# A change to a kernel

A Trainium2 kernel in raw Bass. Each change is traced through the code before it is run; then its result is given, and at the end why.

## The inputs

From the reference program:

~~~python
kernel_name = 'mk_adaln_ffn_d1_seqx_r4_66b874'
~~~

The reference program's inputs, by name, type and shape:

~~~text
x: float32 [4, 512, 512]
cond_2048: float32 [4, 512]
L0_cond_W_emb: float32 [512, 1024]
L0_cond_b_emb: float32 [1024]
L0_cond_g_norm: float32 [512]
L0_cond_W_qkv: float32 [512, 1536]
L0_cond_g_q: float32 [32]
L0_cond_g_k: float32 [32]
L0_cond_W_out: float32 [512, 512]
L0_ffn_ln1_w: float32 [512]
L0_ffn_ln2_w: float32 [512]
L0_ffn_kv_d_w: float32 [512, 128]
L0_ffn_q_d_w: float32 [512, 128]
L0_ffn_k_u_w: float32 [128, 256]
L0_ffn_v_u_w: float32 [128, 512]
L0_ffn_q_u_w: float32 [128, 256]
L0_ffn_rope_k_w: float32 [512, 256]
L0_ffn_rope_q_w: float32 [128, 256]
L0_ffn_o_w: float32 [512, 512]
L0_ffn_sh_gate: float32 [512, 256]
L0_ffn_sh_up: float32 [512, 256]
L0_ffn_sh_down: float32 [256, 512]
L0_ffn_r_gate: float32 [7, 512, 256]
L0_ffn_r_up: float32 [7, 512, 256]
L0_ffn_r_down: float32 [7, 256, 512]
L0_ffn_router_w: float32 [512, 7]
L0_ffn_router_b: float32 [7]
~~~

## The kernel

This version passes the check below. Parts that the changes do not touch are left out, as marked.

~~~python
from contextlib import ExitStack
import math
import numpy as np
import concourse.bass as bass
from concourse import mybir
F32 = mybir.dt.float32
F32R = mybir.dt.float32r
I32 = mybir.dt.int32
ALU = mybir.AluOpType
ACT = mybir.ActivationFunctionType
AX = mybir.AxisListType
P = 128
B, S, D = 4, 512, 512
NT, NC = S // P, D // P
H, DH = 16, 32
# ... lines 16 to 20 left out
HPG, NG = P // DH, H * DH // P
# ... lines 22 to 26 left out
XSTACK = 3 * DH
NSTK = 8
VW = DH + 1
NPR = H // 2
HALF = P // 2
OW = HALF + VW
STEPS_P = 2 * NT
NB = 2 * B
STEPS_H = H * NT
# ... lines 36 to 39 left out
GROUP = 4
NX = 2 * GROUP
def phase(k):
    return 1 if k < B else 2
def normalize(j):
    return ([("square", j, t) for t in range(NT)], [("norm", j, n) for n in range(4)], [("scale", j, t) for t in range(NT)])
def before_heads(j):
    keys = [key for part in normalize(j) for key in part] + [("x", j, c) for c in range(NC)]
    square, norm, scale = normalize(j + 1)
    for n in range(2 * NT):
        keys += [("qk", j, n)] + ([("hsum", j, n - 1)] if n else [])
        keys += {2: square, 5: norm, 6: scale}.get(n, [])
# ... lines 52 to 57 stand in the diff
        for m, key in zip(steps, keys):
            at.setdefault(m, []).append(key)
# ... lines 60 to 68 stand in the diff
            put((43, 43, 44, 44), each("norm2", i, 4))
            put((47, 47, 49, 49), each("scale2", i, NT))
            put((51, 52, 54, 55), each("x2", i, NC))
            put((59, 62), each("router", i, 2))
    if k == 0:
        put((12, 13, 15, 16), each("x", j, NC))
# ... lines 75 to 93 left out
    if after < NB:
        square, norm, scale = normalize(after)
        if phase(j) == 1:
            put((40, 41, 42, 43) if k == 0 else (24, 25, 28, 29), square)
            put((44, 45, 46, 47), norm)
            put((51, 52, 53, 54), scale)
        else:
            put((14, 16, 20, 22), square)
# ... lines 102 to 109 stand in the diff
        put(range(57, 64), [("w2", n) for n in range(7)])
    if k == B:
        put(range(59, 63), [("wo2", n) for n in range(4)])
    if k == NB - 1:
        put((16,), [("upto", k)])
        put(range(50, 50 + NC + NI), [("ws", n) for n in range(NC + NI)])
    return at
FIRST = before_heads(0)
BESIDE = [beside_heads(k) for k in range(NB)]
LAST = NB - 1
AFTER = [("back", LAST, NPR - 1), ("turn_o", LAST, NC - 1)] + [("out", LAST, t) for t in range(NT)]
AFTER += [("square2", LAST, t) for t in range(NT)] + [("x2", LAST, c) for c in range(NC)] + [("router", LAST, n) for n in range(2)]
# ... lines 122 to 128 stand in the diff
def loads_at(m):
    if m % STEPS_P:
        return ()
    q = m // STEPS_P + 3
    return (q // NPR, q % NPR),
# ... lines 134 to 137 left out
for M_ in range(NSTEPS):
    IN_ORDER += [("max", max_turn(M_))] if max_turn(M_) else []
    IN_ORDER += BESIDE[M_ // STEPS_H].get(M_ % STEPS_H, [])
IN_ORDER += AFTER
def numbered(kinds):
    return {key: n for n, key in enumerate(x for x in IN_ORDER if kinds(x))}
# ... lines 144 to 149 stand in the diff
NTILES = NSHARED + NROUTED
ROUTED = range(NSHARED, NTILES)
SPARE = P
def to_second(r):
# ... lines 154 to 158 left out
SMALL_AT, TILES_AT, TILES_SIZE = 1152, 8160, 24576
WEIGHTS_AT, SBUF_END = TILES_AT + TILES_SIZE, 229344
class Ring:
    def __init__(self, name, sem, banks, no=None):
# ... lines 163 to 167 left out
    def bank(self, m):
        return self.banks[self.item(m) % self.n]
# ... lines 170 to 173 left out
    def wait_full(self, eng, m):
        m = self.item(m)
        eng.wait_ge(self.full[m % self.n], m // self.n + 1)
    def wait_read(self, eng, m):
        m = self.item(m)
        eng.wait_ge(self.free[m % self.n], m // self.n + 1)
    def filled(self, ins, m):
        ins.then_inc(self.full[self.item(m) % self.n], 1)
    def cleared(self, ins, m):
        ins.then_inc(self.free[self.item(m) % self.n], 1)
def build(nc, x_d, cond_d, wemb_d, bemb_d, gnorm_d, wqkv_d, gq_d, gk_d, wout_d, ln1_d, ln2_d, kvd_d,
          qd_d, ku_d, vu_d, qu_d, rk_d, rq_d, ow_d, gate_d, up_d, down_d, rw_d, rb_d, cos_d, sin_d,
          out_d):
    dram = lambda name, shape: nc.dram_tensor(name, shape, F32, kind="Internal").ap()
    x1_s = dram("x1_s", (B, P, NT, D))
    acc_s = dram("acc_s", (B * S + SPARE, D))
    acc2_s = dram("acc2_s", (B * S + SPARE, D))
# ... lines 191 to 196 stand in the diff
        at = lambda name, where, shape, dt=F32: nc.alloc_sbuf_tensor_at(name, shape, dt, offset=where)
        class Strip:
            def __init__(self, where):
                self.where = where
            def __call__(self, name, shape, dt=F32):
                t = at(name, self.where, shape, dt)
                self.where += -(-math.prod(shape[1:]) * 4 // 32) * 32
                return t
        small = Strip(SMALL_AT)
        ident, identr = small("ident", [P, P]), small("identr", [P, P], F32R)
        below = small("below", [P, P])
        causal = small("causal", [P, S])
        vcol = small("vcol", [P, 38])
        logits = small("logits", [P, B * NT, NE])
        mask = small("mask", [P, P], F32R)
        modall = small("modall", [P, B, 2 * NC])
        gqk = small("gqk", [P, 1])
# ... lines 214 to 220 stand in the diff
        w_of = small("weight_of_slot", [P, NROUTED])
        expert_of = small("expert_of_tile", [P, NROUTED], I32)
        assert small.where <= TILES_AT
        heads_ = Strip(TILES_AT)
# ... lines 225 to 248 left out
        assert second.where <= first.where
        rest = Strip(first.where)
        split = rest("split", [P, 4, S], F32R)
        probs = rest("probs", [P, NX, S])
        vals = [rest(f"vals{n}", [P, NT, H, VW]) for n in range(2)]
# ... lines 254 to 261 stand in the diff
        junk = rest("junk", [P, S])
        ssh = rest("ssh", [P, NT, 2 * H])
        rope = rest("rope", [P, 2, NT, RD])
        rwt = yt[:, 0, 0:NC * NE].rearrange("p (c e) -> p c e", e=NE)
        vrow = junk[:, 0:P]
        wemb = at("w_emb", rest.where - 4 * (2 * NT * RD + NT * 2 * H + S + 2 * NC * S), [P, NC, 2 * D])
# ... lines 268 to 281 left out
        work.where = last_.where - ew_size * 2 * NR + 4 * 2 * NT * P
# ... lines 283 to 303 left out
        rw_ok, rw_hi, rw_lo = (sem(f"router_weights_{x}") for x in ("scaled", "hi", "lo"))
# ... lines 305 to 315 left out
        hsq, hsum = sem("head_squares"), sem("head_square_sums")
        h_sc = sem("heads_scaled")
        rot_in, rot, rot_add = sem("rotary_inputs"), sem("rotary_terms"), sem("rotary_added")
# ... lines 319 to 324 stand in the diff
        ring = Ring("ring", sem, (0, 1), RING_NO)
        sq = Ring("scores", sem, (2, 3, 6))
        sk = Ring("scoresT", sem, (4, 5))
        o = Ring("pv", sem, (7,))
        es_ld, es_hi, es_lo = (sem(f"shared_{x}") for x in ("loaded", "hi", "lo"))
# ... lines 330 to 351 left out
        side = psum[:, 0, :]
# ... lines 353 to 363 left out
        def wait_stack(eng, p):
            eng.wait_ge(stack_ld[p % 4], 96 * (p // 4 + (1 if p % 4 else 2)))
        FIRST_PARTS, FIRST_SIDE = {"k": {0: 2, 1: 2, 2: 3}, "q": {0: 0, 1: 1, 2: 0}}, {"k": 1, "q": 0}
        block = ctx.enter_context(nc.Block())
        @block.sync
        def _(sp):
            def split_no(j, g):
                return NG * j + g + 1
            def store_k(j, g):
                ring.wait_read(sp, ("turn", j, g, "k"))
                if j:
                    for a in range(2):
                        wait_stack(sp, NPR * (j - 1) + 2 * g + a)
                sp.dma_start(split_s[g][:, 2:4], split[:, 2:4, :].bitcast(F32)).then_inc(k_st, 16)
            def store_q(j, g):
                if j < B:
                    sp.wait_ge(v_lo, VALUE_NO["turn", j, g, "q"] + 1)
                else:
                    ring.wait_read(sp, ("turn", j, g, "q"))
                sp.dma_start(split_s[g][:, 0:2], split[:, 0:2, :].bitcast(F32)).then_inc(q_st, 16)
            def load_pair(k, q):
                p = NPR * k + q
# ... lines 386 to 392 stand in the diff
                        sp.dma_start(stack[DH * role:DH * role + DH, 1 - n, at_:at_ + 2, :].bitcast(F32),
                                     src[:, c, heads, :]).then_inc(stack_ld[p % 4], 16)
            def place_first(c):
                for role in FIRST_PARTS[c]:
                    sp.dma_start(stack[DH * role:DH * role + DH, FIRST_SIDE[c], 0, :].bitcast(F32),
                                 split[0:DH, FIRST_PARTS[c][role], :].bitcast(F32)).then_inc(stack_ld[0], 16)
            def place_rows(p):
                ring.wait_read(sp, ("max", p))
# ... lines 401 to 406 stand in the diff
                if j < B:
                    src = x_d[j].rearrange("(t p) n -> p t n", p=P)
                else:
                    src = x1_s[j - B]
                    sp.wait_ge(y1_st, 16 * (j - B + 1))
                sp.dma_start(xt[:, :, :], src).then_inc(x_ld, 16)
# ... lines 413 to 432 left out
            for row, rows, src in ((16, 8, bemb_d), (24, 4, gnorm_d), (28, 4, ln1_d)):
                sp.dma_start(vrow[row:row + rows, :], src.rearrange("(c p) -> c p", p=P)).then_inc(v_ld, 16)
            for row, src in ((32, gq_d), (33, gk_d)):
                sp.dma_start(vrow[row:row + 1, :].rearrange("a (h d) -> a h d", d=DH),
                             src.rearrange("(a d) -> a d", a=1).unsqueeze(1).broadcast_to([1, HPG, DH])).then_inc(v_ld, 16)
# ... lines 438 to 446 left out
            sp.dma_start(rb[:, 0:NR], rb_d.rearrange("(a e) -> a e", a=1).broadcast_to([P, NR])).then_inc(v2_ld, 16)
            sp.dma_start(o1_raw[:, :, :], wout_d.rearrange("(c p) n -> p c n", p=P)).then_inc(o1_ld, 16)
            sp.wait_ge(c_ok, CONSTANTS)
            for t_ in (acc_s, acc2_s, x2_s):
                sp.dma_start(t_[B * S:, :], oh[:, 0, :].bitcast(F32)).then_inc(spare_set, 16)
# ... lines 452 to 460 left out
                load_pair(0, q)
            for k in range(NB):
                i, j = k - 1, k + 1
# ... lines 464 to 469 stand in the diff
                    for next_, q in loads_at(m):
                        if k + next_ < NB and (k or m):
                            load_pair(k + next_, q)
                    if i >= B and m == 14:
                        load_residuals(i)
                    if m == (22 if k == 0 else 6) and k + 2 < NB:
# ... lines 476 to 482 left out
                    if k == B - 2 and m == 46:
                        ring.wait_full(sp, ("v", B - 1, NT - 1))
                        fc = lambda w: w.rearrange("(c p) n -> p c n", p=P)
                        for to, width, src in ((0, 128, kvd_d), (128, 128, qd_d), (256, 256, rk_d)):
                            sp.dma_start(w2_raw[:, 0:2048].rearrange("p (c n) -> p c n", c=NC)[:, :, to:to + width],
                                         fc(src)).then_inc(w2_ld, 16)
                        for to, width, src in ((W2_KU, 256, ku_d), (W2_Q, 256, qu_d), (W2_Q + 256, 256, rq_d),
                                               (W2_VU, 512, vu_d)):
                            sp.dma_start(w2_raw[:, to:to + width], src).then_inc(w2_ld, 16)
                    if k == B and m == 54:
                        ring.wait_full(sp, ("out", B - 1, NT - 1))
                        sp.dma_start(o2_raw[:, :, :], ow_d.rearrange("(c p) n -> p c n", p=P)).then_inc(o2_ld, 16)
                        sp.dma_start(ln2row[:, :], ln2_d.rearrange("(a n) -> a n", a=1).broadcast_to([P, D])).then_inc(o2_ld, 16)
                    if k == NB - 1 and m == 38:
                        ring.wait_full(sp, ("v", LAST, NT - 1))
                        for to, src in ((0, gate_d), (INNER, up_d)):
                            sp.dma_start(es_raw[:, 0:NC, to:to + INNER],
                                         src[0].rearrange("(c p) i -> p c i", p=P)).then_inc(es_ld, 16)
# ... lines 501 to 509 left out
            def load_expert(e):
                for at_, src in ((0, gate_d), (INNER, up_d)):
                    sp.dma_start(ew_raw[e][:, 0:NC, at_:at_ + INNER],
                                 src[1 + e].rearrange("(c p) i -> p c i", p=P)).then_inc(er_ld[e], 16)
# ... lines 514 to 521 left out
            ring.wait_full(sp, ("out", LAST, NT - 1))
# ... lines 523 to 559 left out
        def _(pe):
# ... lines 561 to 569 left out
            def turn(key, src):
                ring.wait_free(pe, key)
                for t in range(NT):
                    last = nc.tensor.transpose(psum[:, ring.bank(key), t * P:(t + 1) * P], src(t), ident[:, :])
                ring.filled(last, key)
# ... lines 575 to 595 left out
            def beside(key):
# ... lines 597 to 631 left out
                elif kind == "turn":
# ... lines 633 to 638 left out
                    turn(key, lambda t: qk[:, t, col:col + P])
                elif kind == "back":
                    p, = at_
                    o.wait_read(pe, NPR * j + p)
# ... lines 643 to 660 stand in the diff
                            pe.wait_ge(o2_lo, NC)
                    wo, wl_ = (o1h, o1l) if j < B else (o2h, o2l)
                    product(key, o_tokens(t), [(wo[:, c, :], wl_[:, c, :]) for c in range(NC)])
                elif kind == "x2":
# ... lines 665 to 668 left out
                elif kind == "upto":
                    pe.wait_ge(ones_ok, 1)
                    ring.wait_free(pe, key)
                    bank = ring.bank(key)
                    nc.tensor.matmul(psum[:, bank, 0:P], ones[:, :], below[:, :], start=True, stop=True)
                    ring.filled(nc.tensor.matmul(psum[:, bank, P:P + 1], below[:, :], ones[:, 0:1], start=True, stop=True), key)
                elif kind == "router":
                    if at_[0] == 0:
# ... lines 677 to 681 left out
                        last = three(psum[0:NE, ring.bank(key), :], [(rwh[:, c, :], rwl[:, c, :]) for c in range(NC)], chans())
                    else:
                        ring.wait_read(pe, ("router", j, 0))
                        ring.wait_free(pe, key)
                        for t in range(NT):
                            last = nc.tensor.transpose(psum[:, ring.bank(key), t * NE:(t + 1) * NE],
# ... lines 688 to 699 stand in the diff
                key = ("max", p)
                ring.wait_free(pe, key)
                for m in (STEPS_P - 2, STEPS_P - 1):
# ... lines 703 to 709 stand in the diff
                sk.wait_free(pe, M)
# ... lines 711 to 725 stand in the diff
                    for n in (NT - 2, NT - 1):
# ... lines 727 to 733 stand in the diff
            nc.tensor.transpose(psum[:, 2, 0:34], vrow[0:34, :], ident[0:34, 0:34]).then_inc(vT, 1)
            pe.wait_ge(step, 1)
            pe.wait_ge(wemb_ld, 32)
            for m in range(2 * NC):
# ... lines 738 to 818 left out
            def down(i):
# ... lines 820 to 823 left out
                else:
                    o.wait_read(pe, NB * NPR - 1)
# ... lines 826 to 879 left out
        def _(act):
            def copy(out, src):
                return nc.scalar.activation(out, src, ACT.Copy)
# ... lines 883 to 885 left out
            def hi_of(key, out):
                copy(out, bank_of(key)).then_inc(hi_ok, 1)
            def hi_of_value(key, out):
                n = VALUE_NO[key]
                act.wait_ge(v_ok, n + 1)
                copy(out, vs[:, n % 2, :]).then_inc(v_hi, 1)
            def beside(key):
# ... lines 893 to 925 left out
                elif kind == "qk":
# ... lines 927 to 930 left out
                    else:
                        bank = bank_of(key)
                        copy(qk[:, t, c * D:(c + 1) * D].rearrange("p (h d) -> p h d", d=DH)[:, :, 0:RD],
                             bank[:, 0:H * RD].rearrange("p (h d) -> p h d", d=RD)).then_inc(qk_ok, 1)
# ... lines 935 to 938 left out
                elif kind == "v":
                    t, = at_
                    if j >= 2:
                        act.wait_ge(pv_mm, STEPS_H * (j - 1))
                    ring.cleared(copy(vals[j % 2][:, t, :, 0:DH], bank_of(key).rearrange("p (h d) -> p h d", d=DH)), key)
                elif kind == "turn":
# ... lines 945 to 947 left out
                    if NG * j + g:
                        act.wait_ge({"k": k_st, "q": q_st}[c], 16 * (NG * j + g))
                    if c == "q" and j < B:
# ... lines 951 to 975 stand in the diff
                    act.wait_ge(o1_id, n + 1)
                    copy(o1h[:, n, :], o1_raw[:, n, :]).then_inc(o1_hi, 1)
                elif kind == "w2":
# ... lines 979 to 983 left out
                    copy(w2h[:, at_:at_ + width], w2_raw[:, at_:at_ + width]).then_inc(w2_hi, 1)
                elif kind == "wo2":
                    act.wait_ge(o2_ld, 32)
                    copy(o2h[:, n, :], o2_raw[:, n, :]).then_inc(o2_hi, 1)
                else:
                    act.wait_ge(es_ld, 48)
                    copy(esh[:, n, :], es_raw[:, n, :]).then_inc(es_hi, 1)
# ... lines 991 to 994 left out
            copy(identr[:, :], ident[:, :]).then_inc(r_ok, 1)
            copy(mask[:, :], vs[:, 0, 0:P]).then_inc(r_ok, 1)
            act.wait_ge(m_ok, MEMORY)
            for c in range(NC):
                act.wait_ge(w1_ld[c // 2], 32)
                copy(w1h[:, c, :], w1_raw[:, c, :]).then_inc(w1_hi, 1)
            for key in FIRST[NT:]:
                beside(key)
                if key == ("turn", 0, 0, "k"):
                    ring.wait_read(act, key)
                    place_first("k")
                    act.wait_ge(v_lo, VALUE_NO["turn", 0, 0, "q"] + 1)
                    place_first("q")
                if key == ("v", 0, 0):
                    act.wait_ge(rw_ok, 1)
                    copy(rwh[:, :, :], rwt[:, :, :]).then_inc(rw_hi, 1)
            max_rows(0)
            ring.wait_read(act, ("max", 0))
            act.dma_start(stack[XSTACK:XSTACK + 1, 0, 0:2, :].bitcast(F32).rearrange("a h (t c) -> a (h t) c", c=P),
                          mrow[0:2 * NT, :].bitcast(F32)).then_inc(rows_ld[0], 16)
            for M in range(NSTEPS):
                k, m = divmod(M, STEPS_H)
# ... lines 1017 to 1023 stand in the diff
                if max_turn(M) is not None:
                    max_rows(max_turn(M))
                for key in BESIDE[k].get(m, ()):
# ... lines 1027 to 1092 left out
        def _(pool):
            nc.gpsimd.memset(ident[:, :], 0.0).then_inc(c_ok, 1)
# ... lines 1095 to 1106 left out
            nc.gpsimd.memset(oh[:, 0, :].bitcast(F32), 0.0).then_inc(c_ok, 1)
            pool.wait_ge(c_ok, CONSTANTS)
            def lo_of_value(key, hi, out):
                n = VALUE_NO[key]
                pool.wait_ge(v_hi, n + 1)
                nc.gpsimd.tensor_tensor(out, vs[:, n % 2, :], hi.bitcast(F32), ALU.subtract).then_inc(v_lo, 1)
            def beside(key):
# ... lines 1114 to 1119 left out
                elif kind == "qk" and j < B:
# ... lines 1121 to 1126 left out
                    if at_[0] == 0:
                        pool.wait_ge(v_lo, sum(x in VALUE_NO for x in IN_ORDER[:IN_ORDER.index(key)]))
                    src = qk[:, t, c * D:(c + 1) * D]
                    nc.gpsimd.tensor_tensor(vs[:, n % 2, :], src, src, ALU.mult).then_inc(hsq, 1)
                elif kind == "rope":
                    n, = at_
                    t, c = divmod(n, 2)
                    n += 2 * NT * (j - B)
                    pool.wait_ge(rot, n + 1)
                    r = lambda a: vs[:, n % 2, a * 256:(a + 1) * 256].rearrange("p (h d) -> p h d", d=RD)
# ... lines 1137 to 1142 stand in the diff
                        pool.wait_ge(r_ld, 32 * (j - B + 1))
                    ring.wait_read(pool, key)
                    nc.gpsimd.tensor_tensor(yt[:, t, :], yt[:, t, :], res[:, t, :], ALU.add).then_inc(acc_ok, 1)
            def weights(key):
                kind, n = key
                if kind == "wo1":
                    pool.wait_ge(o1_hi, n + 1)
                    nc.gpsimd.tensor_tensor(o1l[:, n, :], o1_raw[:, n, :], o1h[:, n, :].bitcast(F32),
                                            ALU.subtract).then_inc(o1_lo, 1)
                elif kind == "w2":
                    at_, width = W2_CUT[n]
                    pool.wait_ge(w2_hi, n + 1)
                    nc.gpsimd.tensor_tensor(w2l[:, at_:at_ + width], w2_raw[:, at_:at_ + width],
                                            w2h[:, at_:at_ + width].bitcast(F32), ALU.subtract).then_inc(w2_lo, 1)
                elif kind == "wo2":
                    pool.wait_ge(o2_hi, n + 1)
                    nc.gpsimd.tensor_tensor(o2l[:, n, :], o2_raw[:, n, :], o2h[:, n, :].bitcast(F32),
                                            ALU.subtract).then_inc(o2_lo, 1)
                else:
                    pool.wait_ge(es_hi, n + 1)
                    nc.gpsimd.tensor_tensor(esl[:, n, :], es_raw[:, n, :], esh[:, n, :].bitcast(F32),
                                            ALU.subtract).then_inc(es_lo, 1)
# ... lines 1165 to 1167 left out
            for n in range(NC):
                d = o1_raw[:, n, n * P:(n + 1) * P]
                nc.gpsimd.tensor_tensor(d, d, ident[:, :], ALU.add).then_inc(o1_id, 1)
# ... lines 1171 to 1179 left out
            def split_expert(e, c):
                pool.wait_ge(er_hi, 3 * EXPERT_ORDER.index(e) + c + 1)
                nc.gpsimd.tensor_tensor(erl[:, e, 2 * c:2 * c + 2, :], ew_raw[e][:, 2 * c:2 * c + 2, :],
                                        erh[:, e, 2 * c:2 * c + 2, :].bitcast(F32), ALU.subtract).then_inc(er_lo, 1)
# ... lines 1184 to 1223 left out
        def _(dve):
# ... lines 1225 to 1250 left out
            def value(key, s1, s2):
# ... lines 1252 to 1255 left out
                src = psum[:, ring.bank(key), :]
                if s2 is None:
                    V.tensor_scalar(vs[:, n % 2, :], src, s1, None, ALU.mult).then_inc(v_ok, 1)
                else:
                    V.tensor_scalar(vs[:, n % 2, :], src, s1, s2, ALU.mult, ALU.add).then_inc(v_ok, 1)
                dve.wait_ge(v_ok, n + 1)
                dve.sem_inc(ring.free[RING_NO[key] % 2], 1)
            def beside(key):
# ... lines 1264 to 1269 left out
                elif kind == "scale":
                    t, = at_
                    V.tensor_scalar(xt[:, t, :], xt[:, t, :], rst[:, 0, t:t + 1], None, ALU.mult).then_inc(x_n, 1)
# ... lines 1273 to 1296 left out
                elif kind == "hscale":
# ... lines 1298 to 1301 left out
                    V.tensor_tensor(x, x, r.unsqueeze(3).broadcast_to([P, NT, HPG, DH]), ALU.mult).then_inc(h_sc, 1)
                elif kind == "rope":
# ... lines 1304 to 1317 left out
                    V.tensor_tensor(t2[:, :, RD // 2:RD], x[:, :, 0:RD // 2], wide(rope[:, 1, t, RD // 2:RD], RD // 2),
                                    ALU.mult).then_inc(rot, 1)
                elif kind == "turn":
# ... lines 1321 to 1323 left out
                    else:
                        n = {"q": 0, "k": 2}[c]
                        lo_of(key, split[:, n, :], split[:, n + 1, :])
# ... lines 1327 to 1339 stand in the diff
                    t, = at_
                    ring.wait_full(dve, key)
                    if j < B:
                        if t == 0:
                            dve.wait_ge(y1_st, 16 * j)
                        ring.cleared(V.tensor_copy(yt[:, t, :], psum[:, ring.bank(key), :]), key)
# ... lines 1346 to 1354 left out
                elif kind == "scale2":
# ... lines 1356 to 1360 left out
                    V.scalar_tensor_tensor(out=res[:, t, :], in0=res[:, t, :], scalar=rst2[:, 0, t:t + 1], in1=ln2row[:, :],
                                           op0=ALU.mult, op1=ALU.mult).then_inc(h_n, 1)
                elif kind == "upto":
                    ring.wait_full(dve, key)
                    bank = ring.bank(key)
# ... lines 1366 to 1377 left out
                elif kind == "router":
                    ring.wait_full(dve, key)
                    if at_[0] == 0:
                        ring.cleared(V.tensor_copy(junk[0:NE, :], psum[0:NE, ring.bank(key), :]), key)
                    else:
                        V.tensor_tensor(logits[:, (j - B) * NT:(j - B + 1) * NT, :],
                                        psum[:, ring.bank(key), 0:NT * NE].rearrange("p (t e) -> p t e", e=NE),
                                        rb[:, :].unsqueeze(1).broadcast_to([P, NT, NE]), ALU.add).then_inc(lg_ok, 1)
# ... lines 1386 to 1394 stand in the diff
                else:
                    x = psum[:, sq.bank(M), 0:(t + 1) * P]
                    sq.cleared(V.tensor_tensor_reduce(out=x, in0=x, in1=causal[:, (NT - 1 - t) * P:], scale=-1.0, scalar=-NEG,
                                                      op0=ALU.add, op1=ALU.min, accum_out=out), M)
            for n in range(2):
                V.memset(vals[n][:, :, :, :], 1.0).then_inc(m_ok, 1)
            V.memset(stack[XSTACK:XSTACK + 1, 1, :, :].bitcast(F32), 1.0).then_inc(m_ok, 1)
            V.memset(psum[DH:HALF, o.banks[0], :], 0.0).then_inc(m_ok, 1)
# ... lines 1403 to 1409 left out
            for c in range(NC):
                dve.wait_ge(w1_hi, c + 1)
                V.tensor_tensor(w1l[:, c, :], w1_raw[:, c, :], w1h[:, c, :].bitcast(F32), ALU.subtract).then_inc(w1_lo, 1)
# ... lines 1413 to 1419 left out
            for key in FIRST[3 * NT:]:
# ... lines 1421 to 1424 left out
                if key == ("turn", 0, 0, "k"):
                    dve.wait_ge(rw_hi, 1)
                    V.tensor_tensor(rwl[:, :, :], rwt[:, :, :], rwh[:, :, :].bitcast(F32), ALU.subtract).then_inc(rw_lo, 1)
            for M in range(LEAD):
                maximum(M)
            for M in range(NSTEPS):
                if M + LEAD < NSTEPS:
                    maximum(M + LEAD)
                if M < NSTEPS:
                    k, m = divmod(M, STEPS_H)
                    for key in BESIDE[k].get(m, ()):
                        if key[0] == "w2":
                            n = key[1]
                            if n < NC:
                                dve.wait_ge(w2_ld, 7 * 16)
                                w = w2_raw[:, n * 512:(n + 1) * 512]
                                V.tensor_scalar(w, w, vcol[:, 28 + n:29 + n], None, ALU.mult).then_inc(w2_sc, 1)
                        elif key[0] not in ("wo1", "wo2", "ws"):
                            beside(key)
                    if k == LAST and m == 1:
                        ring.wait_full(dve, ("v", LAST, NT - 1))
                        V.memset(ones[:, :], 1.0).then_inc(ones_ok, 1)
            def lo_of_x(i):
                dve.wait_ge(x_hi, i + 1)
                V.tensor_tensor(xtl[:, i % 2].rearrange("p c t -> p (c t)"), psum[:, XB[i % 2], :],
                                xth[:, i % 2].rearrange("p c t -> p (c t)").bitcast(F32), ALU.subtract).then_inc(x_lo, 1)
            def hidden(i):
# ... lines 1452 to 1455 left out
                V.tensor_tensor(hv[:, q, :], psum[:, GB[q], INNER:], sg[:, q, :], ALU.mult).then_inc(h_v, 1)
            def lo_of_h(i):
                q = i % 2
                dve.wait_ge(h_hi, i + 1)
                V.tensor_tensor(htl[:, q].rearrange("p n t -> p (n t)"), psum[:, HB, q * INNER:(q + 1) * INNER],
                                hth[:, q].rearrange("p n t -> p (n t)").bitcast(F32), ALU.subtract).then_inc(h_lo, 1)
            def tile_out(i):
# ... lines 1463 to 1468 left out
                V.tensor_scalar(yb[:, q, :], psum[:, YB, :], w_of[:, r:r + 1], None, ALU.mult).then_inc(y_out, 1)
# ... lines 1470 to 1487 left out
            def choose_second():
# ... lines 1489 to 1491 left out
                for d in (1, 2, 4, 8):
                    src, at_ = counts[at_], 2 if at_ == 1 else 1
                    glink(V.tensor_tensor(counts[at_][:, 8:, :], src[:, 8:, :], src[:, 8 - d:8 - d + B * NT, :], ALU.add))
                assert glink.n == STEP_COUNTED
            def weigh_and_place():
# ... lines 1497 to 1509 left out
                for d in (1, 2, 4):
                    src, at_ = ends[at_], 2 if at_ == 1 else 1
# ... lines 1512 to 1556 left out
            def split_expert(e, c):
                dve.wait_ge(er_hi, 3 * EXPERT_ORDER.index(e) + c + 1)
                V.tensor_tensor(erl[:, e, 2 * c:2 * c + 2, :], ew_raw[e][:, 2 * c:2 * c + 2, :],
                                erh[:, e, 2 * c:2 * c + 2, :].bitcast(F32), ALU.subtract).then_inc(er_lo2, 1)
# ... lines 1561 to 1665 left out
~~~

## The check

Each version is built for the chip and then run in the instruction-level simulator with its race detector on. The run must end, and the outputs must be finite and agree with the reference within bounds. A version can fail by a data race, a semaphore race, a deadlock, NaN or inf, wrong values, a read of memory that it has not written, or a refusal by the build. The simulator fills memory that was never written with NaN and refuses most reads of bytes that still belong to an earlier tile.

## Change 1, to the kernel above

~~~diff
--- before.py
+++ after.py
@@ -52,6 +52,8 @@
     keys += [("hsum", j, 2 * NT - 1)] + [("hnorm", j, n) for n in range(4)] + [("hscale", j, 0, c) for c in "kq"]
     keys += [("v", j, t) for t in range(NT - 1)] + [("turn", j, 0, c) for c in "qk"] + [("v", j, NT - 1)]
     return keys + [("hscale", j, 1, c) for c in "kq"] + [("turn", j, 1, c) for c in "qk"]
+def by_turns(k, p):
+    return k == NB - 1 and p >= NPR - 2
 def beside_heads(k):
     i, j, after, at = k - 1, k + 1, k + 2, {}
     def put(steps, keys):
@@ -60,9 +62,19 @@
     each = lambda kind, b, n: [(kind, b, x) for x in range(n)]
     turns = lambda b, g: [("turn", b, g, c) for c in "kq"]
     hscales = lambda b, g: [("hscale", b, g, c) for c in "kq"]
+    for b in (i, k):
+        past = STEPS_H * (k - b)
+        for p in range(NPR if b >= 0 else 0):
+            if not by_turns(b, p):
+                keys = [(11, ("sums", b, p))]
+                if p % 2:
+                    c = p // 2
+                    keys += [(14, ("inverse", b, c)), (15, ("inverse_out", b, c)), (17, ("inverse_in", b, c)),
+                             (20, ("divide", b, c)), (21, ("o_split", b, c))]
+                for m, key in keys:
+                    if 0 <= STEPS_P * p + m - past < STEPS_H:
+                        put((STEPS_P * p + m - past,), [key])
     if i >= 0:
-        put((5,), [("back", i, NPR - 1)])
-        put((8,), [("turn_o", i, NC - 1)])
         put((23, 27, 31, 35) if phase(j) == 1 else (25, 29, 33, 37), each("out", i, NT))
         if phase(i) == 2:
             put((28, 33, 36, 41), each("square2", i, NT))
@@ -102,8 +114,8 @@
             put((26, 27, 28, 30), norm)
             put((31, 35, 36, 39), scale)
         put((60, 61, 62, 63), each("x", after, NC))
-    put(range(13, 64, STEPS_P), each("back", k, NPR - 1))
-    put((38, 46, 57), each("turn_o", k, NC - 1))
+    if k == NB - 1:
+        put((61,), [("back", k, NPR - 2)])
     if k == 0:
         put(range(40, 40 + NC), [("wo1", n) for n in range(NC)])
     if k == B - 2:
@@ -122,7 +134,11 @@
 def head_step(M):
     k, m = divmod(M, STEPS_H)
     p, n = divmod(m, STEPS_P)
-    return k, 2 * p + n % 2, n // 2
+    return k, p, n % 2, n // 2
+def head_of(p, side):
+    return p // 2 * HPG + p % 2 + 2 * side
+def slot_of(p, side):
+    return p % 4 * 2 + side
 def max_turn(M):
     p, m = divmod(M + TURN_AHEAD, STEPS_P)
     return p if m == 0 and 0 < p < NB * NPR else None
@@ -144,6 +160,7 @@
 RING_NO = numbered(lambda x: x[0] in ("max", "x", "qk", "v", "turn", "kv_d", "q_d", "back", "turn_o", "out", "x2", "router", "upto"))
 VALUE_NO = numbered(lambda x: x[0] in ("x", "turn") and x[1] < B and x[-1] != "k")
 HI_NO = numbered(lambda x: x[0] in ("kv_d", "q_d", "turn_o", "x2") or x[0] in ("x", "turn") and x not in VALUE_NO)
+DIVIDED = [(k, c) for k in range(NB) for c in range(NC) if not by_turns(k, 2 * c)]
 NV = len(VALUE_NO)
 NSHARED = B * NT
 NROUTED = (2 * B * S - NR) // P + NR
@@ -191,6 +208,7 @@
     x2_s = dram("x2_s", (B * S + SPARE, D))
     by_batch = lambda t: t[0:B * S].rearrange("(b t p) n -> b p t n", t=NT, p=P)
     split_s = dram("split_s", (NG, P, 4, S))
+    inv_s = dram("inverse_s", (2, HPG // 2, S))
     with ExitStack() as ctx:
         sem = lambda name: ctx.enter_context(nc.semaphore(name))
         psum = ctx.enter_context(nc.psum_tensor("psum", [P, 8, 512], F32))
@@ -214,7 +232,7 @@
         sst, rst = small("sst", [P, NT]), small("rst", [P, 2, NT])
         sst2, rst2 = small("sst2", [P, NT]), small("rst2", [P, 2, NT])
         rsh = small("rsh", [P, 2, NT * 2 * H])
-        nmax, rden = small("nmax", [P, 2, 2 * NT]), small("rden", [P, 2, NT, 2])
+        nmax, rden = small("nmax", [P, 2, 2 * NT]), small("prob_sums", [P, HPG * NT])
         rwh, rwl = small("rwh", [P, NC, NE], F32R), small("rwl", [P, NC, NE], F32R)
         rb = small("rb", [P, NE])
         row_of = small("row_of_slot", [P, NROUTED], I32)
@@ -254,8 +272,9 @@
         vs = rest("vs", [P, 2, S])
         stack = rest("stack", [P, 2, NSTK, S], F32R)
         oh, ol = rest("o_hi", [P, NC, S], F32R), rest("o_lo", [P, NC, S], F32R)
-        oc = rest("o_chunk", [P, 2, NT, P])
-        ev = rest("o_pair", [P, 2, S])
+        raw, inv = rest("o_chunk", [P, 2, S]), rest("inverse_sums", [P, S])
+        oc = at("o_by_tokens", rest.where - 4 * S, [P, NT, P])
+        ev = rest("o_pair", [P, S])
         mrow = rest("max_rows", [P, P], F32R)
         yt = rest("yt", [P, NT, D])
         xh, xl = rest("xh", [P, NC, S], F32R), rest("xl", [P, NC, S], F32R)
@@ -319,6 +338,9 @@
         k_st, q_st = sem("split_k_stored"), sem("split_q_stored")
         stack_ld, rows_ld = [sem(f"stack_loaded{i}") for i in range(4)], [sem(f"max_rows_loaded{i}") for i in range(2)]
         pv_mm = sem("pv_products")
+        sums_ld, heads_mv = sem("prob_sums_loaded"), sem("odd_pair_moved")
+        inv_ok, inv_st, inv_ld = sem("sums_inverted"), sem("inverse_sums_stored"), sem("inverse_sums_loaded")
+        o_div, o_hi, o_lo = sem("o_divided"), sem("o_hi_ready"), sem("o_lo_ready")
         y1_st = sem("x1_stored")
         r_ld, acc_ok, acc_st, x2_st = sem("residuals_loaded"), sem("acc_ready"), sem("acc_stored"), sem("x2_rows_stored")
         lg_ok = sem("logits_ready")
@@ -386,7 +408,7 @@
                 if p >= 4:
                     sk.wait_full(sp, STEPS_P * (p - 4) + STEPS_P - 1)
                 src = split_s[q // 2].rearrange("(h p) c t -> p c h t", p=DH)
-                heads, at_ = slice(q % 2 * 2, q % 2 * 2 + 2), p % 4 * 2
+                heads, at_ = slice(q % 2, HPG, 2), p % 4 * 2
                 for n, (stored, parts) in enumerate(((k_st, (2, 2, 3)), (q_st, (0, 1, 0)))):
                     sp.wait_ge(stored, 16 * split_no(k, q // 2))
                     for role, c in enumerate(parts):
@@ -401,6 +423,30 @@
                 at_ = p % 4 * 2
                 sp.dma_start(stack[XSTACK:XSTACK + 1, 0, at_:at_ + 2, :].bitcast(F32).rearrange("a h (t c) -> a (h t) c", c=P),
                              mrow[DH * (p % 2):DH * (p % 2) + 2 * NT, :].bitcast(F32)).then_inc(rows_ld[p % 2], 16)
+            def take_sums(k, p):
+                n = NPR * k + p
+                o.wait_read(sp, n)
+                src = ev if p % 2 else raw[:, p // 2 % 2, :]
+                for side in range(2):
+                    row = HALF * side + DH
+                    to = HALF * (p % 2) + DH * side
+                    sp.dma_start(rden[to:to + DH, :], src[row:row + 1, :]).then_inc(sums_ld, 16)
+                if p % 2:
+                    sp.wait_ge(sums_ld, 32 * n)
+                    for side in range(2):
+                        to = HALF * side + DH
+                        sp.dma_start(raw[to:to + DH, p // 2 % 2, :],
+                                     ev[HALF * side:HALF * side + DH, :]).then_inc(heads_mv, 16)
+            def store_inverse(k, c):
+                sp.wait_ge(inv_ok, NC * k + c + 1)
+                sp.dma_start(inv_s.rearrange("o a (d n) -> (o a d) n", d=DH), rden[:, :]).then_inc(inv_st, 16)
+            def load_inverse(k, c):
+                sp.wait_ge(inv_st, 16 * (NC * k + c + 1))
+                if NC * k + c:
+                    sp.wait_ge(o_div, NC * k + c)
+                for n in range(HPG):
+                    sp.dma_start(inv[DH * n:DH * n + DH, :],
+                                 inv_s[n % 2, n // 2:n // 2 + 1, :].broadcast_to([DH, S])).then_inc(inv_ld, 16)
             def load_x(j):
                 if j:
                     ring.wait_full(sp, ("x", j - 1, NC - 1))
@@ -464,6 +510,13 @@
                 for m in range(STEPS_H):
                     if max_turn(k * STEPS_H + m) is not None:
                         place_rows(max_turn(k * STEPS_H + m))
+                    for key in BESIDE[k].get(m, ()):
+                        if key[0] == "sums":
+                            take_sums(*key[1:])
+                        elif key[0] == "inverse_out":
+                            store_inverse(*key[1:])
+                        elif key[0] == "inverse_in":
+                            load_inverse(*key[1:])
                     for key in BESIDE[k].get(m - 2, ()):
                         if key[0] == "turn":
                             {"k": store_k, "q": store_q}[key[3]](*key[1:3])
@@ -643,18 +696,20 @@
                     ring.wait_free(pe, key)
                     for t in range(NT):
                         last = nc.tensor.transpose(psum[:, ring.bank(key), t * P:t * P + OW],
-                                                   ev[0:OW, p % 2, t * P:(t + 1) * P], ident[0:OW, 0:OW])
+                                                   (ev if p % 2 else raw[:, p // 2 % 2, :])[0:OW, t * P:(t + 1) * P],
+                                                   ident[0:OW, 0:OW])
                     ring.filled(last, key)
                 elif kind == "turn_o":
                     c, = at_
                     for p in (2 * c, 2 * c + 1):
                         ring.wait_read(pe, ("back", j, p))
-                    turn(key, lambda t: oc[:, c % 2, t, :])
+                    turn(key, lambda t: oc[:, t, :])
                 elif kind == "out":
                     t, = at_
                     if t == 0:
-                        for c in (NC - 2, NC - 1):
-                            ring.wait_read(pe, ("turn_o", j, c))
+                        pe.wait_ge(o_lo, sum(b <= j for b, c in DIVIDED))
+                        if j == LAST:
+                            ring.wait_read(pe, ("turn_o", j, NC - 1))
                         if j == 0:
                             pe.wait_ge(o1_lo, NC)
                         if j == B:
@@ -688,12 +743,12 @@
                                                        junk[0:NE, t * P:(t + 1) * P], ident[0:NE, 0:NE])
                     ring.filled(last, key)
             def scores(M):
-                k, h, t = head_step(M)
+                k, q, side, t = head_step(M)
                 if M % STEPS_P == 0:
                     wait_stack(pe, M // STEPS_P)
                 sq.wait_free(pe, M)
                 n = (t + 1) * P if phase(k) == 2 else S
-                st = stack[0:XSTACK, :, h % NSTK]
+                st = stack[0:XSTACK, :, slot_of(q, side)]
                 sq.filled(nc.tensor.matmul(psum[:, sq.bank(M), 0:n], st[:, 0, t * P:(t + 1) * P], st[:, 1, 0:n],
                                            start=True, stop=True), M)
             def turn_max(p):
@@ -703,7 +758,7 @@
                     sq.wait_read(pe, STEPS_P * p + m)
                 ring.filled(nc.tensor.transpose(psum[0:2 * NT, ring.bank(key), 0:P], nmax[:, p % 2, :], ident[:, :]), key)
             def scores_t(M):
-                k, h, t = head_step(M)
+                k, q, side, t = head_step(M)
                 if M % STEPS_P == 0:
                     p = M // STEPS_P
                     pe.wait_ge(rows_ld[p % 2], 16 * (p // 2 + 1))
@@ -711,15 +766,15 @@
                 masked = phase(k) == 2
                 lo = t * P if masked else 0
                 bank = sk.bank(M)
-                st = stack[0:XSTACK + 1, :, h % NSTK]
+                st = stack[0:XSTACK + 1, :, slot_of(q, side)]
                 last = nc.tensor.matmul(psum[:, bank, lo:S], st[:, 1, t * P:(t + 1) * P], st[:, 0, lo:S],
                                         start=True, stop=not masked)
                 if masked:
                     last = nc.tensor.matmul(psum[:, bank, lo:lo + P], identr[:, :], mask[:, :], start=False, stop=True)
                 sk.filled(last, M)
             def pv(M):
-                k, h, t = head_step(M)
-                p, side = M // STEPS_P, h % 2 * HALF
+                k, q, side, t = head_step(M)
+                p, at_ = M // STEPS_P, side * HALF
                 if M % STEPS_P == 0:
                     o.wait_free(pe, p)
                 if M % STEPS_H == 0:
@@ -727,7 +782,7 @@
                         ring.wait_read(pe, ("v", k, n))
                 sk.wait_read(pe, M)
                 lo = t * P if phase(k) == 2 else 0
-                nc.tensor.matmul(psum[side:side + VW, o.bank(p), lo:S], vals[k % 2][:, t, h, :], probs[:, M % NX, lo:S],
+                nc.tensor.matmul(psum[at_:at_ + VW, o.bank(p), lo:S], vals[k % 2][:, t, head_of(q, side), :], probs[:, M % NX, lo:S],
                                  start=(t == 0), stop=(t == NT - 1)).then_inc(pv_mm, 1)
             pe.wait_ge(c_ok, CONSTANTS)
             pe.wait_ge(v_ld, 6 * 16)
@@ -951,25 +1006,35 @@
                         hi_of_value(key, split[:, 0, :])
                     else:
                         hi_of(key, split[:, {"q": 0, "k": 2}[c], :])
-                elif kind == "turn_o":
+                elif kind == "o_split":
                     c, = at_
                     if j == 0 and c == 0:
                         act.wait_ge(spare_set, 3 * 16)
                     if j and c == 0:
                         ring.wait_full(act, ("out", j - 1, NT - 1))
+                    act.wait_ge(o_div, NC * j + c + 1)
+                    copy(oh[:, c, :], raw[:, c % 2, :]).then_inc(o_hi, 1)
+                elif kind == "turn_o":
+                    c, = at_
                     hi_of(key, oh[:, c, :])
             def place_first(c):
                 for role in FIRST_PARTS[c]:
                     act.dma_start(stack[DH * role:DH * role + DH, FIRST_SIDE[c], 1, :].bitcast(F32),
-                                  split[DH:2 * DH, FIRST_PARTS[c][role], :].bitcast(F32)).then_inc(stack_ld[0], 16)
+                                  split[2 * DH:3 * DH, FIRST_PARTS[c][role], :].bitcast(F32)).then_inc(stack_ld[0], 16)
             def max_rows(p):
                 key = ("max", p)
                 ring.cleared(copy(mrow[DH * (p % 2):DH * (p % 2) + 2 * NT, :], bank_of(key)[0:2 * NT, 0:P]), key)
             def pair_out(p):
                 act.wait_ge(pv_mm, STEPS_P * (p + 1))
-                if p >= 2:
-                    ring.wait_full(act, ("back", *divmod(p - 2, NPR)))
-                o.cleared(copy(ev[0:OW, p % 2, :], psum[0:OW, o.bank(p), :]), p)
+                if p % 2:
+                    act.wait_ge(sums_ld, 32 * (p - 1))
+                    act.wait_ge(heads_mv, 32 * (p // 2))
+                    to = ev
+                else:
+                    if p >= 4:
+                        act.wait_ge(o_lo, p // 2 - 1)
+                    to = raw[:, p // 2 % 2, :]
+                o.cleared(copy(to[0:OW, :], psum[0:OW, o.bank(p), :]), p)
             def weights(key):
                 kind, n = key
                 if kind == "wo1":
@@ -1017,7 +1082,7 @@
                 sk.wait_full(act, M)
                 if M >= NX:
                     act.wait_ge(pv_mm, M - NX + 1)
-                lo = head_step(M)[2] * P if phase(k) == 2 else 0
+                lo = head_step(M)[3] * P if phase(k) == 2 else 0
                 sk.cleared(nc.scalar.activation(probs[:, M % NX, lo:S], psum[:, sk.bank(M), lo:S], ACT.Exp, scale=SCALE), M)
                 if pair_done(M) is not None:
                     pair_out(pair_done(M))
@@ -1137,6 +1202,11 @@
                     nc.gpsimd.tensor_tensor(
                         qk[:, t, c * D:(c + 1) * D].rearrange("p (h d) -> p h d", d=DH)[:, :, RD:DH],
                         r(0), r(1), ALU.add).then_inc(rot_add, 1)
+                elif kind == "o_split":
+                    c, = at_
+                    pool.wait_ge(o_hi, NC * j + c + 1)
+                    nc.gpsimd.tensor_tensor(ol[:, c, :], raw[:, c % 2, :], oh[:, c, :].bitcast(F32),
+                                            ALU.subtract).then_inc(o_lo, 1)
                 elif kind == "out" and j >= B:
                     t, = at_
                     if t == 0:
@@ -1327,13 +1397,22 @@
                 elif kind == "turn_o":
                     c, = at_
                     lo_of(key, oh[:, c, :], ol[:, c, :])
+                elif kind == "inverse":
+                    c, = at_
+                    dve.wait_ge(sums_ld, 64 * (NC * j + c + 1))
+                    V.reciprocal(rden[:, :], rden[:, :]).then_inc(inv_ok, 1)
+                elif kind == "divide":
+                    c, = at_
+                    dve.wait_ge(heads_mv, 32 * (NC * j + c + 1))
+                    dve.wait_ge(inv_ld, 64 * (NC * j + c + 1))
+                    V.tensor_tensor(raw[:, c % 2, :], raw[:, c % 2, :], inv[:, :], ALU.mult).then_inc(o_div, 1)
                 elif kind == "back":
                     p, = at_
                     ring.wait_full(dve, key)
                     src = psum[:, ring.bank(key), :].rearrange("p (t a d) -> p t a d", a=2, d=HALF)
-                    r = rden[:, p % 2]
+                    r = rden[:, p % 2 * 2 * NT:(p % 2 + 1) * 2 * NT].rearrange("p (t a) -> p t a", a=2)
                     link(V.reciprocal(r, src[:, :, :, DH]))
-                    to = oc[:, p // 2 % 2, :, p % 2 * 2 * DH:(p % 2 + 1) * 2 * DH].rearrange("p t (a d) -> p t a d", d=DH)
+                    to = oc.rearrange("p t (a o d) -> p t a o d", o=2, d=DH)[:, :, :, p % 2]
                     ring.cleared(V.tensor_tensor(to, src[:, :, :, 0:DH], r.unsqueeze(3).broadcast_to([P, NT, 2, DH]),
                                                  ALU.mult), key)
                 elif kind == "out":
@@ -1386,9 +1465,9 @@
                         dve.wait_ge(lg_ok, j - B + 1)
                         dve.sem_inc(ring.free[RING_NO[key] % 2], 1)
             def maximum(M):
-                k, h, t = head_step(M)
+                k, q, side, t = head_step(M)
                 sq.wait_full(dve, M)
-                c = h % 2 * NT + t
+                c = side * NT + t
                 out = nmax[:, M // STEPS_P % 2, c:c + 1]
                 if phase(k) == 1:
                     sq.cleared(V.tensor_reduce(out, psum[:, sq.bank(M), :], AX.X, ALU.max, negate=True), M)
~~~

### Trace

1. Hunks, in order.
- `by_turns`: true only for k=7, p=6 and 7.
- `beside_heads`: adds sums, inverse, inverse_out, inverse_in, divide and o_split keys. Most `back`/`turn_o` keys go; `back` (7,6) stays at step 61.
- `head_step`, `head_of`, `slot_of`: pair (q) is now heads q%2 and q%2+2 of group q//2.
- `DIVIDED`: 31 entries.
- `inv_s` in DRAM, [2,2,512].
- `rden` is [P,16]; `raw` [P,2,S], `inv` [P,S], `oc` placed over `inv`, `ev` [P,S].
- Semaphores `sums_ld`, `heads_mv`, `inv_ok`, `inv_st`, `inv_ld`, `o_div`, `o_hi`, `o_lo`.
- SP: `load_pair` heads, `take_sums`, `store_inverse`, `load_inverse` and their calls.
- PE: sources of `back`/`turn_o`, waits of `out`, stack slots, `vals` heads.
- ACT: `o_split`, `place_first`, `pair_out`. Pool: low half of `o_split`. DVE: `inverse`, `divide`, `back`, `maximum`.

2. Space. Before: `oc` 2·4·128·4 = 4096 bytes and `ev` 4096. After: `raw` 4096, `inv` 2048, `ev` 2048. The total is equal, and `oc` at `rest.where - 4 * S` is exactly `inv`. `rden` is 64 bytes before and after. The hand offset of `wemb` does not move. Closed.

3. Head mapping. Pair q=0 takes heads 0 and 2, q=1 takes 1 and 3, q=2 takes 4 and 6. `slice(q % 2, HPG, 2)` loads 0,2 or 1,3, and `slot_of` gives p%4·2+side, matching `at_`. `place_first` now takes `split[2 * DH:3 * DH]`, head 2, for slot 1. `head_of(1,1)` = 0+1+2 = 3. The `nmax` column is side·4+t, the order the rows are copied in. Closed.

4. Layout of the chunk. An even pair writes `raw` rows 0..96: head 0 in 0..31, its sum in row 32, head 2 in 64..95, its sum in row 96. The odd pair goes to `ev`; its heads move to `raw` rows 32..63 and 96..127. That gives heads 0,1,2,3 in order. Rows 33..63 come from PSUM rows zeroed by `V.memset(psum[DH:HALF, ...])`. Rows 97..127 are written by the move before `divide` reads them. Sums land in `rden` at 64·(p%2)+32·side, so `inv_s[o, a]` is [parity, side]; `inv_s[n % 2, n // 2]` for n=1 is odd pair, side 0, head 1. Values fit.

5. Count of `sums_ld`. Each pair adds 2·16 = 32. `inverse` waits 64·(4j+c+1), all pairs up to the odd one. First chunk: 64, pairs 0 and 1 complete. Could later increments help meet it? SP issues the next even pair's sums at relative step 8·2+11 = 27 from pair 0, after `store_inverse` at 8+15 = 23, which waits `inv_ok`. So every odd pair's sums are complete before the next even pair's are issued. Closed for this wait.

6. `pair_out` for odd p waits `sums_ld` at 32·(p-1). For p=3 this is 64. Pair 2's sums may be in flight, yet by step 5 they were issued only after 64 was reached. The wait is not ambiguous, and it protects `ev` as last read for pair 1. For p=63 it needs 32·62; pairs 0..61 supply 62·32. Closed.

7. The wait inside `take_sums` for an odd pair, n=1. SP has issued, at step 11, `rden[...] <- src[row:row + 1, :]` twice from `raw` rows 32 and 96 (value due 32). At step 19 it passes `o.wait_read(sp, 1)`, issues two more transfers from `ev` on the same `sums_ld` (value due 64), and only then executes `sp.wait_ge(sums_ld, 32 * n)`, that is 32. Then it writes `raw[to:to + DH, ...]` at rows 32..63 and 96..127.
Does anything complete pair 0's transfers before pair 1's are issued? `o.wait_read` for pair 1 follows ACT's `pair_out(1)`, whose waits are `sums_ld` ≥ 0, `heads_mv` ≥ 0 and `pv_mm`. None needs 32. DVE's `inverse` waits 64 later. PE's o-bank wait needs only ACT's copy.
So four transfers can be in flight with a wait for 32. Pair 1's two can supply the 32 while both of pair 0's are pending, or engine increments can mix. The Trainium skill's DMA page says completion is not FIFO per issuing engine, and that two DMAs in flight sharing one semaphore let a wait pass on the later one's increments. The same queue gives no help.

8. A middle trip, n=3. Entering, `sums_ld` is 64 by step 5. Pair 2 adds to 96, pair 3 to 128, and the wait is for 96. `pair_out(3)` waited 64 only. The same ambiguity recurs. The last is n=61: wait 1952, issued total 1984, known complete 1920.

9. Consequence of 7: the move into `raw` row 32 has no certain order after the read of row 32 by pair 0's sum transfer. That is also a write-after-read hazard on SBUF. The cause, and what is met first, is the wait, which precedes the move.

10. Other counters. `heads_mv`: `pair_out` of odd p waits 32·(p//2), complete batches; the next batch follows that wait. `inv_st`: SP waits each store before the next. `inv_ld`: four transfers, 64 each, and the next batch waits `o_div`. None mixes.

11. Reuse. `rden` gets new sums at relative step 27, after `load_inverse` at 25 waited `inv_st`. `raw` slot reuse at even p≥4 waits `o_lo` ≥ p//2-1, chunk p//2-2 split. `oh` c=0 waits for the previous `out`. `out` for j waits `o_lo` 4(j+1); chunk 3's split is at 56+21-64 = 13, before step 23. For LAST it is 31, plus `turn_o`. `oc` over `inv`: the last `divide` is at 40+20 = 60 on DVE and `back` is at 61; there DVE waits for `back`'s reciprocal (`link`), and so for the earlier `divide`, before it writes `oc`. Closed.

12. Deadlock. SP at step 15 waits DVE's `inverse` of step 14, which waits sums that SP issued at step 11. `load_inverse` waits a previous `divide` four steps or more back. The row placement each pair needs is issued before these waits. No cycle appears in the printed lines.

13. Weighing. Values, space and counts agree. The fault is the shared `sums_ld`: a wait for 32·n with 32·(n+1) outstanding and nothing forcing pair n-1 first, present in the first chunk. In timed order the old transfers, issued eight steps earlier, would normally be done, so values would likely be right; the detector should still report a wait that different increments can meet. The data race on `raw` comes behind it.

Verdict before the run: it fails with a semaphore race (chance of passing: 14 in 100).

### Result

The version failed with a semaphore race.

~~~text
SemaphoreRace: SP (I-265) waits for semaphore $154 prob_sums_loaded >= 32, which can be met by SP (I-244) (incremented it to 16), SP (I-245) (incremented it to 32) and also by SP (I-262) (incremented it to 48), SP (I-263) (incremented it to 64): on hardware the wait may pass after either.
~~~

## Trying a fix

Step 7 found it: I-265 is `sp.wait_ge(sums_ld, 32 * n)` at n=1, I-244 and I-245 are pair 0's sum transfers, and I-262 and I-263 pair 1's. The wait must precede pair 1's issue; `raw`'s later move then stays covered too.

~~~diff
--- before.py
+++ after.py
@@ -428,4 +428,6 @@
                 o.wait_read(sp, n)
                 src = ev if p % 2 else raw[:, p // 2 % 2, :]
+                if p % 2:
+                    sp.wait_ge(sums_ld, 32 * n)
                 for side in range(2):
                     row = HALF * side + DH
@@ -433,5 +435,4 @@
                     sp.dma_start(rden[to:to + DH, :], src[row:row + 1, :]).then_inc(sums_ld, 16)
                 if p % 2:
-                    sp.wait_ge(sums_ld, 32 * n)
                     for side in range(2):
                         to = HALF * side + DH
~~~

Every odd pair now issues its sums only after pairs 0 to n-1 have delivered exactly 32·n, so no later transfer can meet that wait. Even pairs already follow `inv_ok`, which follows the full count. The move still comes after the wait, so row 32 of `raw` has been read. No count or space changes, and the awaited transfers depend on nothing later. The remaining risk is a second fault in the many other new orderings or in lines left out. Chance of passing: 80 in 100.

The patched version deadlocked.

~~~text
DeadlockException: Deadlock detected!
simulate(): machine quiescent with 21 timeline(s) still parked — deadlock:
  core 0 I-12417: parked on SemWait { wait: SyncWait { sync_type: semaphore, id: 169, ant_name: Some("ring_full1"), wait_mode: sem_ge_imm, wait_value: Some(40), wait_reg: None }, receive_overhead_ns: 4 }
  core 0 I-15373: parked on SemWait { wait: SyncWait { sync_type: semaphore, id: 160, ant_name: Some("o_hi_ready"), wait_mode: sem_ge_imm, wait_value: Some(5), wait_reg: None }, receive_overhead_ns: 35 }
  core 0 I-15375: parked on DeviceAcquire { device: Engine { engine: Pool, component: WAIT_STAGE }, role: OTHER, parts: DeviceParts { mask: 65535, mode: 0 } }
  core 0 I-15377: parked on DeviceAcquire { device: Engine { engine: Pool, component: WAIT_STAGE }, role: OTHER, parts: DeviceParts { mask: 65535, mode: 0 } }
[cut]
~~~

### A second try, on top of the first

The first cause was right: its race is gone, and a deadlock it hid now shows; the list is cut. I-15373 waits for `o_hi` ≥ 5, so four chunks were split and (1, 0) is missing. For that chunk ACT first executes `ring.wait_full(act, ("out", j - 1, NT - 1))`, likely I-12417's wait. Change 1 puts the split at 8 + 21 = step 29, but `out` of batch 0 runs at 23, 27, 31, 35. ACT stands at 29 while PE needs its exponentials to reach 35. In phase 2 the last `out` is at 37, so those batches have the same slip. The split must follow 37 and precede `pair_out` of relative pair 4, which waits for its low half and cannot come before that pair's last exponential, step 39. Step 38, where `turn_o` stood, serves.

~~~diff
--- before.py
+++ after.py
@@ -71,5 +71,5 @@
                     c = p // 2
                     keys += [(14, ("inverse", b, c)), (15, ("inverse_out", b, c)), (17, ("inverse_in", b, c)),
-                             (20, ("divide", b, c)), (21, ("o_split", b, c))]
+                             (20, ("divide", b, c)), (21 if c else 30, ("o_split", b, c))]
                 for m, key in keys:
                     if 0 <= STEPS_P * p + m - past < STEPS_H:
~~~

Chunk 0's split moves to 8 + 30 = 38 on ACT and Pool, after every `out` and before chunk 1's split at 45, so the `o_hi` and `o_lo` counts keep their order. `raw` slot 0 is next written by pair 4's copy, which waits for that `o_lo`; ACT's part precedes it in program order. Space is unchanged. The tight gap before that copy and left-out Pool or PE waits are the risk, besides faults behind this stop. Chance of passing: 77 in 100.

The patched version passed the check.

The passing run confirms both edits together; the first edit alone ended the race message, the second was not run without it, and the patched version was not run on a chip. `pv` waits for ACT's exponentials through the printed `sk.wait_read(pe, M)`, but the PE loop that places `out` among those steps is left out, so the cycle rests partly on lines not shown. Both faults are cured. Given up: pair n's sum transfers cannot start beside unfinished earlier ones, and chunk 0's split comes nine steps later.

## Why change 1 failed

The deciding rule is on the Trainium skill's DMA page: completion is not FIFO per issuing engine, so transfers that may be in flight together can meet one another's counts on a shared semaphore. An uncounted increment is safe when it is ordered after the wait, which is what moving the wait ahead of the odd pair's issue supplies. Before the change no DMA carried the sums: DVE's `back` took them from PSUM, ordered by the ring.

The second fault has another rule: an engine that runs its queue in order may wait only for events that the other engine can reach without its later work. Before the change `turn_o` of chunk 0 at step 38 came after the last `out`, so the wait on it could be met.

On a chip (not run) the move into `raw` rows 32..63 could overwrite row 32 before pair 0's sums were read, giving wrong divisors.

The trace in hindsight. Step 7 decided the reported race. Step 12 was false in effect: "No cycle appears in the printed lines" overlooked ACT's `o_split` of c=0, whose step 29 for k≥1 comes before the `out` at 35 or 37 that it waits for. The deadlock appeared once the race was gone, and passing after a move to step 38 bears it out. Step 11 named this wait without comparing its steps; it set a split against an `out` for chunk 3 alone. Step 9's hazard on `raw` is closed by the same wait as the race, since the move follows it.

To carry over. When DMAs of successive items share one semaphore, check for each wait that every increment it does not count is ordered after the wait or after the increments that it counts. When work moves to an earlier step, compare that step with the step of the event it waits for on another engine.
